# A change to a kernel

A Trainium2 kernel in raw Bass. Each change is traced through the code before it is run; then its result is given, and at the end why.

## The inputs

From the reference program:

~~~python
kernel_name = 'mk_xattn_ffn_d2_seqx_r4_a54dd8'
~~~

The reference program's inputs, by name, type and shape:

~~~text
x: float32 [32, 100, 256]
ctx_1024: float32 [32, 361, 256]
L0_xattn_Wq: float32 [256, 256]
L0_xattn_bq: float32 [256]
L0_xattn_Wk: float32 [256, 256]
L0_xattn_bk: float32 [256]
L0_xattn_Wv: float32 [256, 256]
L0_xattn_bv: float32 [256]
L0_xattn_Wo: float32 [256, 256]
L0_xattn_bo: float32 [256]
L0_ffn_centroids: float32 [8, 256]
L0_ffn_w1: float32 [8, 256, 1024]
L0_ffn_b1: float32 [8, 1024]
L0_ffn_w2: float32 [8, 1024, 256]
L0_ffn_b2: float32 [8, 256]
L0_ffn_gamma: float32 [8, 256]
L0_ffn_beta: float32 [8, 256]
L1_xattn_Wq: float32 [256, 512]
L1_xattn_Wk: float32 [256, 512]
L1_xattn_Wv: float32 [256, 512]
L1_xattn_Wo: float32 [512, 256]
L1_xattn_bo: float32 [256]
L1_ffn_gate_w: float32 [32, 256]
L1_ffn_expert_gate: float32 [32, 128, 256]
L1_ffn_expert_up: float32 [32, 128, 256]
L1_ffn_expert_down: float32 [32, 256, 128]
L1_ffn_shared_gate_w: float32 [128, 256]
L1_ffn_shared_up_w: float32 [128, 256]
L1_ffn_shared_down_w: float32 [256, 128]
~~~

## The kernel

This version passes the check below. Parts that the changes do not touch are left out, as marked.

~~~python
from contextlib import ExitStack
import concourse.bass as bass
from concourse import mybir
F32 = mybir.dt.float32
F32R = mybir.dt.float32r
I32 = mybir.dt.int32
ALU = mybir.AluOpType
ACT = mybir.ActivationFunctionType
AX = mybir.AxisListType
ds = bass.ds
P = 128
NB, S, D = 32, 100, 256
NK = 361
# ... lines 14 to 16 left out
DC = D // P
T = NB * S
E0, F0, FC = 8, 1024, 8
SLOT_TILE = 256
SLOT_SHIFT = 8
N_ST = (T + E0 * (SLOT_TILE - 1)) // SLOT_TILE
SLOTS = N_ST * SLOT_TILE
E1, G1, GE = 32, 8, 4
TOP_G, TOP_K = 4, 8
TT = T // P
EPS = 1e-5
# ... lines 28 to 40 left out
        ins = nc.tensor.matmul(out, x, y, start=first and n == 0, stop=last and n == len(parts) - 1)
    return ins
class Memory:
    in_use = []
    def __init__(self, nc, ctx, stage):
        self.nc, self.ctx, self.stage = nc, ctx, stage
    def sb(self, name, shape, dt=F32):
        return self.ctx.enter_context(self.nc.sbuf_tensor(f"{self.stage}_{name}", shape, dt))
    def ps(self, name, shape=(P, 512)):
        return self.ctx.enter_context(self.nc.psum_tensor(f"{self.stage}_{name}", list(shape), F32))
    def sem(self, name):
        handle = self.nc.alloc_semaphore(name=f"{self.stage}_{name}")
        Memory.in_use.append(handle)
        return handle
# ... lines 55 to 58 left out
def queries_block(nc, lvl, x, q_t, ident, nch, wq_dram, bq_dram, scale, x_dram, q_dram, stats, ident_dram):
    G = 4
    with ExitStack() as ctx:
        m = Memory(nc, ctx, f"q{lvl}")
        wq = m.sb("wq", [P, DC, nch * P])
        bq = m.sb("bq", [P, nch])
        mv = m.sb("mv", [S, NB, 2])
        sd = m.sb("sd", [S, NB])
        rstd = m.sb("rstd", [S, NB])
        xn = [m.sb(f"xn{j}", [S, D]) for j in range(2)]
        xg = [m.sb(f"xg{j}", [P, DC, G * S]) for j in range(2)]
        if q_dram is not None:
            one = m.sb("one", [P, 1])
            q_g = [m.sb(f"q_g{j}", [P, nch, G * S]) for j in range(2)]
            q_s = [[m.sb(f"q_s{j}_{i}", [P, nch, G * S], F32R) for i in range(2)] for j in range(2)]
            q_high, q_low = m.sem("q_high"), m.sem("q_low")
# ... lines 75 to 77 left out
        loaded, stats_done, var_ready, sd_ready, xn_ready, t_done, t_evac, q_done, q_evac = (
            m.sem(n) for n in ("loaded", "stats_done", "var_ready", "sd_ready", "xn_ready",
                               "t_done", "t_evac", "q_done", "q_evac"))
# ... lines 81 to 83 left out
        block = ctx.enter_context(nc.Block())
# ... lines 85 to 106 left out
        def _(pool):
            if q_dram is None:
                return
            nc.gpsimd.memset(one[:, :], 1.0).then_inc(q_low, 1)
            def split(g, half, gp):
                if isinstance(g, int) and g == 0:
                    pool.wait_ge(q_low, 1)
                pool.wait_ge(q_evac, g * nch + nch)
                if not isinstance(g, int) or g >= 2:
                    pool.wait_ge(q_stored[gp], half * 32)
                nc.gpsimd.tensor_tensor(q_s[gp][0][:, :, :], q_g[gp][:, :, :],
                                        one[:, :].unsqueeze(2).to_broadcast([P, nch, G * S]),
                                        ALU.mult).then_inc(q_high, 1)
                pool.wait_ge(q_high, g + 1)
                nc.gpsimd.tensor_tensor(q_s[gp][1][:, :, :], q_g[gp][:, :, :], q_s[gp][0][:, :, :].bitcast(F32),
                                        ALU.subtract).then_inc(q_low, 1)
            peeled(nc.gpsimd, NB // G, split)
        @block.vector
        def _(dve):
# ... lines 126 to 146 left out
            def evacuate(g, half, gp):
                if q_dram is not None and (not isinstance(g, int) or g >= 2):
                    dve.wait_ge(q_low, g)
                for c in range(nch):
                    dve.wait_ge(q_done, g * nch + c + 1)
                    bank = ps_q[(gp * nch + c) % 4]
# ... lines 153 to 166 left out
        def _(act):
            act.wait_ge(var_ready, 1)
            nc.scalar.activation(sd[:, :], sd[:, :], ACT.Sqrt).then_inc(sd_ready, 1)
            def group(g, half, gp):
                if not isinstance(g, int) or g >= 2:
                    act.wait_ge(q_done, (g - 1) * nch)
                for k in range(G):
                    act.wait_ge(t_done, g * G + k + 1)
                    nc.scalar.copy(xg[gp][:, :, k * S:(k + 1) * S],
                                   ps_t[k % 2][:, 0:DC * S].rearrange("p (c s) -> p c s", c=DC)).then_inc(t_evac, 1)
            peeled(nc.scalar, NB // G, group)
        @block.tensor
        def _(pe):
            def project(g, half, gp):
# ... lines 181 to 183 left out
                for c in range(nch):
                    bank = ps_q[(gp * nch + c) % 4]
# ... lines 186 to 203 left out
def attention0_block(nc, x, ident, ctx_dram, wk_dram, wv_dram, wo_dram, bk_dram, bv_dram, bo_dram, q_dram,
                     stats):
    H, PAIRS, DK, VN = 16, 8, 16, 32
# ... lines 207 to 210 left out
    with ExitStack() as ctx:
        m = Memory(nc, ctx, "a0")
        two, three, four = range(2), range(3), range(4)
# ... lines 214 to 255 left out
        block = ctx.enter_context(nc.Block())
        def exists(b):
            return 0 <= b < NB
# ... lines 259 to 295 left out
        def _(pool):
# ... lines 297 to 301 left out
            def split_ctx(b):
                pool.wait_ge(ctx_high, b + 1)
                nc.gpsimd.tensor_tensor(ctx_s[b % 3][1][:, :, :], ctx_t[b % 2][:, :, :],
                                        ctx_s[b % 3][0][:, :, :].bitcast(F32), ALU.subtract).then_inc(ctx_low, 1)
# ... lines 306 to 345 left out
        def _(dve):
# ... lines 347 to 369 left out
            def split_max(b, half):
# ... lines 371 to 374 left out
                at = slice(half * PAIRS, (half + 1) * PAIRS)
# ... lines 376 to 399 left out
            def statistics(b):
                dve.wait_ge(x_ready, b + 1)
                nc.vector.bn_stats(stats[:, b, :], x[:, b, :])
# ... lines 403 to 418 left out
        def _(act):
            act.wait_ge(wk_loaded, 16)
            nc.scalar.copy(wk_s[0][:, :, :], wk_raw[:, :, :]).then_inc(w_high, 1)
            def split_ctx(b):
                act.wait_ge(ctx_loaded[b % 2], 16 * (b // 2 + 1))
                if b >= 3:
                    act.wait_ge(v_done, KC * (b - 2))
                nc.scalar.copy(ctx_s[b % 3][0][:, :, :], ctx_t[b % 2][:, :, :]).then_inc(ctx_high, 1)
# ... lines 427 to 458 left out
            def evacuate_v(b, kc):
# ... lines 460 to 462 left out
                rows = min(P, NK - kc * P)
# ... lines 464 to 486 left out
        def _(pe):
# ... lines 488 to 495 left out
            def project_v(b, kc):
                rows = min(P, NK - kc * P)
# ... lines 498 to 529 left out
            def weighted(b, g):
# ... lines 531 to 535 left out
                for kc in range(KC):
                    rows = min(P, NK - kc * P)
                    for j in four:
                        at = kc * 2 * S + j % 2 * S
# ... lines 540 to 549 left out
            def transpose_out(b):
                pe.wait_ge(o_ready, b + 1)
                rows = o_row[:, :, :].rearrange("p h d -> p (h d)")
# ... lines 553 to 570 left out
            for b in range(-2, NB + 1):
                for s in range(PAIRS):
# ... lines 573 to 599 left out
                    if s == 2 and exists(b - 1):
                        pe.wait_ge(*side_free)
                        unstack(b - 1)
                        side_free = (o_ready, b)
                    if s == 5 and exists(b - 1):
                        pe.wait_ge(*side_free)
                        transpose_out(b - 1)
                        side_free = (ot_ready, b)
                    if s == 7 and exists(b - 1):
# ... lines 609 to 618 stand in the diff
        w_raw = m.sb("w_raw", [P, DC, NCH * P])
        wk_s = [m.sb(f"wk_s{i}", [P, DC, NCH * P], F32R) for i in two]
        wv_s = [m.sb(f"wv_s{i}", [P, DC, NCH * P], F32R) for i in two]
        wo = m.sb("wo", [P, NCH, D])
        bo = m.sb("bo", [S, D])
        ctx_t = [m.sb(f"ctx{j}", [P, DC, NKE]) for j in two]
# ... lines 625 to 630 stand in the diff
        v = [m.sb(f"v{j}", [P, KC, NCH * P]) for j in two]
        neg_max = m.sb("neg_max", [S, 2, H])
        row_sum = m.sb("row_sum", [S, 2, H])
        row_inv = m.sb("row_inv", [S, 2, H])
        prob = [m.sb(f"prob{j}", [S, NKP]) for j in range(6)]
        prob_t = [m.sb(f"prob_t{j}", [P, KC * S]) for j in range(4)]
        o_t = m.sb("o_t", [P, NCH, S])
        ps_s = [m.ps(f"ps_s{j}") for j in three]
        ps_p = [m.ps(f"ps_p{j}") for j in two]
        ps_v = m.ps("ps_v")
# ... lines 641 to 651 stand in the diff
        CLEARED = 10
        block = ctx.enter_context(nc.Block())
        def exists(b):
# ... lines 655 to 660 stand in the diff
        def _(sp):
            def load_ctx(b):
                sp.dma_start(ctx_t[b % 2][:, :, 0:NK], ctx_dram[b]).then_inc(ctx_loaded[b % 2], 16)
# ... lines 664 to 678 stand in the diff
            sp.dma_start(wo[:, :, :], wo_dram).then_inc(loaded, 16)
            sp.dma_start(bo[:, :], bo_dram.partition_broadcast(S)).then_inc(loaded, 16)
            sp.wait_ge(w_low, 1)
            sp.dma_start(w_raw[:, :, :], wv_dram).then_inc(wv_loaded, 16)
            for b in range(-1, NB):
                if exists(b + 1):
                    swap_q(b + 1)
                if exists(b + 3) and b + 3 >= 2:
                    sp.wait_ge(ctx_low, b + 2)
                    load_ctx(b + 3)
                for c in range(NCH):
                    if exists(b + 1):
                        stack_k(b + 1, c)
        @block.gpsimd
        def _(pool):
            for j in two:
                nc.gpsimd.memset(ql[j][:, :, :].bitcast(F32), 0.0).then_inc(cleared, 1)
            def split_ctx(b):
                pool.wait_ge(ctx_high, b + 1)
                nc.gpsimd.tensor_tensor(ctx_s[b % 2][1][:, :, :], ctx_t[b % 2][:, :, :],
                                        ctx_s[b % 2][0][:, :, :].bitcast(F32), ALU.subtract).then_inc(ctx_low, 1)
            def split_w(w_s, n):
                pool.wait_ge(w_high, n + 1)
# ... lines 702 to 716 stand in the diff
                nc.gpsimd.tensor_scalar(prob[n % 6][:, 0:NK], prob[n % 6][:, 0:NK], row_inv[:, b % 2, h:h + 1], None,
# ... lines 718 to 734 stand in the diff
                        split_ctx(b + 2)
        @block.vector
        def _(dve):
            for j in two:
# ... lines 739 to 742 left out
            def reduce(n):
                b, h = n // H, n % H
# ... lines 745 to 747 left out
            def invert(n):
                b, h = n // H, n % H
                dve.wait_ge(p_ready, n + 1)
                if n >= 2 * H:
                    dve.wait_ge(n_ready, n - 2 * H + 1)
                nc.vector.reciprocal(row_inv[:, b % 2, h:h + 1], row_sum[:, b % 2, h:h + 1]).then_inc(inv_ready, 1)
            def copy_transposed(n):
                dve.wait_ge(t_done, n + 1)
# ... lines 756 to 761 stand in the diff
                    dve.wait_ge(k_stacked[(b - 1) % 2], STACKED * ((b - 1) // 2 + 1))
                nc.vector.tensor_tensor(kl[:, c, :], ps_x[c % 2][:, 0:NKE], ks[b % 2][:, c, 0, :].bitcast(F32),
                                        ALU.subtract).then_inc(k_low, 1)
            def evacuate_v(b, kc):
                dve.wait_ge(v_done, KC * b + kc + 1)
                if b >= 2 and kc == 0:
                    dve.wait_ge(pv_done, 4 * (b - 1))
                rows = min(P, NK - kc * P)
                nc.vector.tensor_copy(v[b % 2][0:rows, kc, :], ps_x[(kc + 1) % 2][0:rows, 0:NCH * P]).then_inc(v_ready, 1)
            def add_out(b):
# ... lines 772 to 778 stand in the diff
                        reduce(n)
                    if h == 0 and exists(b):
                        evacuate_v(b, 2)
                    if 1 <= h <= NCH and exists(b + 1):
                        k_lower(b + 1, h - 1)
                    if head_exists(n - 1):
# ... lines 785 to 790 stand in the diff
                        evacuate_v(b + 1, h - 6)
        @block.scalar
        def _(act):
            def split_w(w_s, sem):
                act.wait_ge(sem, 16)
                nc.scalar.copy(w_s[0][:, :, :], w_raw[:, :, :]).then_inc(w_high, 1)
            def split_ctx(b):
                act.wait_ge(ctx_loaded[b % 2], 16 * (b // 2 + 1))
                if b >= 2:
                    act.wait_ge(v_done, KC * (b - 1))
                nc.scalar.copy(ctx_s[b % 2][0][:, :, :], ctx_t[b % 2][:, :, :]).then_inc(ctx_high, 1)
            def probs(n):
                b, h = n // H, n % H
                act.wait_ge(max_ready, n + 1)
                if n >= 6:
                    act.wait_ge(t_done, n - 5)
                if n >= 2 * H:
                    act.wait_ge(inv_ready, n - 2 * H + 1)
                nc.scalar.activation(prob[n % 6][:, 0:NK], ps_s[n % 3][0:S, 0:NK], ACT.Exp, bias=neg_max[:, b % 2, h:h + 1],
                                     accum_out=row_sum[:, b % 2, h:h + 1]).then_inc(p_ready, 1)
            def k_upper(b, c):
                act.wait_ge(k_done, NCH * b + c + 1)
                if b >= 2 and c == 0:
                    act.wait_ge(s_done, (b - 1) * H)
# ... lines 815 to 826 stand in the diff
                nc.scalar.copy(halves(qh[b % 2])[rows, :, j, :], q_sw[b % 2][rows, :, :]).then_inc(q_high, 1)
            def copy_out(b):
                act.wait_ge(pv_done, 4 * b + 4)
                if b >= 1:
                    act.wait_ge(out_done, b)
# ... lines 832 to 840 stand in the diff
                        k_upper(b + 1, h - 1)
                    if head_exists(n):
                        probs(n)
                    if h == 0 and exists(b + 1):
# ... lines 845 to 847 left out
                    if h == 4 and exists(b + 2):
                        split_ctx(b + 2)
# ... lines 850 to 852 left out
        def _(pe):
            def scores(n):
                b, h = n // H, n % H
                if h == 0:
                    pe.wait_ge(k_stacked[b % 2], STACKED * (b // 2 + 1))
                    pe.wait_ge(q_low, 2 * b + 2)
                    pe.wait_ge(q_high, 4 * b + 4)
                if n >= 3:
                    pe.wait_ge(p_ready, n - 2)
                for i, q in enumerate((qh, ql)):
# ... lines 863 to 872 stand in the diff
                ins.then_inc(t_done, 1)
            def weighted(n):
                b, p = n // H, n % H // 2
                if p == 0:
                    pe.wait_ge(v_ready, KC * (b + 1))
                    if b >= 1:
                        pe.wait_ge(o_ready, b)
                pe.wait_ge(t_ready, n + 2)
                for kc in range(KC):
                    rows = min(P, NK - kc * P)
                    for j in two:
                        ins = nc.tensor.matmul(ps_v[64 * j:64 * j + DK, p * S:(p + 1) * S],
                                               v[b % 2][0:rows, kc, (2 * p + j) * DK:(2 * p + j + 1) * DK],
                                               prob_t[(n + j) % 4][0:rows, kc * S:(kc + 1) * S],
                                               start=(kc == 0), stop=(kc == KC - 1))
                ins.then_inc(pv_done, 1)
            def project_k(b, c):
# ... lines 890 to 895 left out
                elif c >= 2:
                    pe.wait_ge(k_low, NCH * b + c - 1)
# ... lines 898 to 901 left out
            def project_out(b):
                pe.wait_ge(o_ready, b + 1)
                if exists(b + 2):
                    pe.wait_ge(k_low, NCH * (b + 2) + 3)
                for c in range(NCH):
                    ins = nc.tensor.matmul(ps_x[0][0:S, 0:D], o_t[:, c, :], wo[:, c, :], start=(c == 0),
                                           stop=(c == NCH - 1))
                ins.then_inc(out_done, 1)
            def project_v(b, kc):
                if kc == 0:
                    pe.wait_ge(k_low, NCH * b + 4)
                elif kc == 1:
                    pe.wait_ge(k_low, NCH * b + 3)
                    if b >= 2:
                        pe.wait_ge(x_ready, b - 1)
                else:
                    pe.wait_ge(v_ready, KC * b + 1)
                rows = min(P, NK - kc * P)
                for k in range(DC):
                    ins = split_product(nc, ps_x[(kc + 1) % 2][0:rows, 0:NCH * P],
                                        [t[:, k, kc * P:kc * P + rows] for t in ctx_s[b % 2]],
# ... lines 923 to 935 stand in the diff
                        weighted(n - PV_LAG)
                    if h < NCH and exists(b + 1):
                        project_k(b + 1, h)
                    if h == 4 and exists(b - 1):
# ... lines 940 to 942 left out
def variances(nc, dve, n, stats, mv, sd, stats_done, stats_before, var_ready):
    for b in range(n):
        last = nc.vector.bn_aggr(mv[:, b, :], stats[:, b, :])
    last.then_inc(stats_done, 1)
    dve.wait_ge(stats_done, stats_before + 1)
    nc.vector.tensor_scalar_add(sd[:, :], mv[:, :, 1], EPS).then_inc(var_ready, 1)
class ExpertWeights:
    def __init__(self, nc, ctx, tile_expert, w1_dram, w2_dram):
        m = Memory(nc, ctx, "w0")
        self.nc, self.tile_expert, self.w1_dram, self.w2_dram = nc, tile_expert, w1_dram, w2_dram
        two = range(2)
# ... lines 954 to 957 left out
        self.w_high, self.w_low = m.sem("w_high"), m.sem("w_low")
        self.w1_loaded = [m.sem(f"w1_loaded{j}") for j in two]
        self.w2_loaded = [m.sem(f"w2_loaded{j}") for j in two]
# ... lines 961 to 972 left out
    def high_parts(self, weight, parts):
        for w, high in zip(self.pieces(weight), self.pieces(parts[0])):
            self.nc.scalar.copy(high, w).then_inc(self.w_high, 1)
    def low_parts(self, engine, tensor_tensor, count, weight, parts):
        for i, (w, high, low) in enumerate(zip(self.pieces(weight), self.pieces(parts[0]), self.pieces(parts[1]))):
            engine.wait_ge(self.w_high, count + i + 1)
            tensor_tensor(low, w, high.bitcast(F32), ALU.subtract).then_inc(self.w_low, 1)
def route_block(nc, weights, x, stats, alpha, slot, tile_expert, ident, xs_dram, cent_dram, tri_dram, prio_dram, starts_dram):
    G = 4
    NG = NB // G
    with ExitStack() as ctx:
# ... lines 984 to 994 left out
        mv = m.sb("mv", [S, NB, 2])
        sd = m.sb("sd", [S, NB])
        rstd = m.sb("rstd", [S, NB])
# ... lines 998 to 1002 left out
        before = m.sb("before", [S, E0, NB])
# ... lines 1004 to 1020 left out
        block = ctx.enter_context(nc.Block())
# ... lines 1022 to 1029 left out
        def _(sp):
            sp.dma_start(cent[:, :, :], cent_dram).then_inc(loaded, 16)
            sp.dma_start(tri[:, :], tri_dram).then_inc(loaded, 16)
            sp.dma_start(prio[:, :], prio_dram.partition_broadcast(S)).then_inc(loaded, 16)
            sp.dma_start(starts[:, :], starts_dram.rearrange("(o n) -> o n", o=1)).then_inc(loaded, 16)
            sp.wait_ge(zero_set, 1)
            zv = xs_dram.rearrange("(q p r) d -> q p (r d)", q=4, p=P)
            for k in range(4):
                sp.dma_start(zv[k], zero[:, :, :].rearrange("p r d -> p (r d)")).then_inc(zeroed, 16)
            sp.wait_ge(slot_ready, 1)
            e = weights.expert(0)
            weights.load_w1(e, 0)
            weights.load_w2(e, 0)
            weights.load_w1(weights.expert(1), 1)
        @block.gpsimd
        def _(pool):
            nc.gpsimd.memset(zero[:, :, :], 0.0).then_inc(zero_set, 1)
            def add_f(g, half, p):
                pool.wait_ge(f_ready, g * G + G)
                nc.gpsimd.tensor_tensor(some(x, g), some(x, g), some(f, g), ALU.add).then_inc(x_ready, 1)
            unrolled(add_f)
            pool.wait_ge(zeroed, 64)
            pool.wait_ge(slot_ready, 1)
            for b in range(NB):
                pool.wait_ge(xh_ready, b + 1)
                nc.gpsimd.indirect_dma_start(
                    out=xs_dram, out_offset=bass.IndirectOffsetOnAxis(ap=slot[:, b:b + 1], axis=0),
                    in_=f[:, b, :], in_offset=None, bounds_check=SLOTS - 1).then_inc(scattered, 16)
            pool.wait_ge(scattered, 16 * NB)
# ... lines 1059 to 1205 left out
def experts0_block(nc, weights, ident, xs_dram, ys_dram, affine_dram, b2_dram):
    H2 = SLOT_TILE // P
    UG = FC // 4
    with ExitStack() as ctx:
        m = Memory(nc, ctx, "e0")
        two = range(2)
# ... lines 1212 to 1224 left out
        (t_done, h_ready, u_done, hid_ready, hid_high, hid_low, y_done, y_ready) = (
            m.sem(n) for n in ("t_done", "h_ready", "u_done", "hid_ready", "hid_high", "hid_low",
                               "y_done", "y_ready"))
# ... lines 1228 to 1230 left out
        block = ctx.enter_context(nc.Block())
        def later(j, n):
            return not isinstance(j, int) or j >= n
        def exists(j):
            return not isinstance(j, int) or j < N_ST
# ... lines 1236 to 1275 left out
        def _(pool):
            def tile(j, half, p):
                if exists(j + 1):
                    weights.low_parts(pool, nc.gpsimd.tensor_tensor, j * 4 + 6, w2[1 - p], w2_s[1 - p])
                if exists(j + 2):
                    weights.low_parts(pool, nc.gpsimd.tensor_tensor, j * 4 + 8, w1[p], w1_s[p])
                pool.wait_ge(y_ready, (j + 1) * H2)
                pool.dma_start(ys_dram[ds(j * SLOT_TILE, SLOT_TILE), :].rearrange("(s p) d -> p s d", p=P),
                               y[p][:, :, :]).then_inc(stored[p], 16)
            peeled(nc.gpsimd, N_ST, tile)
            for p in two:
                pool.wait_ge(stored[p], 16 * N_ST // 2)
# ... lines 1288 to 1329 left out
        def _(act):
            def split(j, half, p, which):
                weight, parts, loaded = ((w1[p], w1_s[p], w1_loaded[p]), (w2[p], w2_s[p], w2_loaded[p]))[which]
# ... lines 1333 to 1359 left out
        def _(pe):
            def transposes(j, half, p):
# ... lines 1362 to 1368 left out
                ins.then_inc(t_done, 1)
# ... lines 1370 to 1395 left out
                if exists(j + 2):
                    transposes(j + 2, half + 1, p)
                down(j, p)
            transposes(0, 0, 0)
# ... lines 1400 to 1433 stand in the diff
    with ExitStack() as ctx:
        m = Memory(nc, ctx, "tk")
        gate = m.sb("gate", [P, DC, E1])
        lower = m.sb("lower", [P, G1 * G1])
        stats = m.sb("stats", [P, TT, 6])
        mv = m.sb("mv", [P, TT, 2])
        sd = m.sb("sd", [P, TT])
        rstd = m.sb("rstd", [P, TT])
        xn = [m.sb(f"xn{j}", [P, D]) for j in range(R)]
# ... lines 1443 to 1447 left out
        same = m.sb("same", [P, TT, G1, G1])
# ... lines 1449 to 1456 left out
        (loaded, x_loaded, stats_done, var_ready, sd_ready, xn_ready, t_done, high_ready,
         low_ready, l_done, l_ready, score_ready, chain) = (
            m.sem(n) for n in ("loaded", "x_loaded", "stats_done", "var_ready", "sd_ready",
                               "xn_ready", "t_done", "high_ready", "low_ready", "l_done", "l_ready",
                               "score_ready", "chain"))
        block = ctx.enter_context(nc.Block())
        @block.sync
        def _(sp):
            sp.dma_start(x3_dram.rearrange("(b s) d -> s b d", s=S), x[:, :, :]).then_inc(x_loaded, 16)
            sp.dma_start(gate[:, :, :], gate_dram).then_inc(loaded, 16)
            sp.dma_start(lower[:, :], lower_dram.partition_broadcast(P)).then_inc(loaded, 16)
            sp.wait_ge(x_loaded, 16)
            sp.dma_start(acc[:, :, :], x3_dram.rearrange("(t p) d -> p t d", p=P)).then_inc(x_loaded, 16)
# ... lines 1470 to 1528 left out
        def _(pool):
            for k in range(TT):
                pool.wait_ge(high_ready, 2 * k + 2)
                at = slice(k * P, (k + 1) * P)
                nc.gpsimd.tensor_tensor(x_s[1][:, :, at], xf[k % R][:, :, :], x_s[0][:, :, at].bitcast(F32),
                                        ALU.subtract).then_inc(low_ready, 1)
        @block.scalar
        def _(act):
            act.wait_ge(var_ready, 1)
            nc.scalar.activation(sd[:, :], sd[:, :], ACT.Sqrt).then_inc(sd_ready, 1)
            for k in range(TT):
                act.wait_ge(t_done, k + 1)
                if k >= R:
                    act.wait_ge(l_done, k + 1 - R)
                    act.wait_ge(low_ready, k + 1 - R)
                src = ps_t[k % R][:, 0:DC * P].rearrange("p (c s) -> p c s", c=DC)
                nc.scalar.copy(xf[k % R][:, :, :], src).then_inc(high_ready, 1)
                nc.scalar.copy(x_s[0][:, :, k * P:(k + 1) * P], src).then_inc(high_ready, 1)
            act.wait_ge(l_ready, 2)
            nc.scalar.activation(score[:, :, :].rearrange("p t e -> p (t e)"),
                                 logit[:, :, :].rearrange("p t e -> p (t e)"), ACT.Sigmoid).then_inc(score_ready, 1)
# ... lines 1550 to 1571 left out
def experts1_block(nc, acc, x_s, comb, w_dram, out_dram):
# ... lines 1573 to 1577 left out
    with ExitStack() as ctx:
        m = Memory(nc, ctx, "e1")
        two = range(2)
# ... lines 1581 to 1594 left out
        block = ctx.enter_context(nc.Block())
# ... lines 1596 to 1602 left out
        def _(sp):
            def load(e, half, p):
                if later(e, 2):
                    sp.wait_ge(w_low, e - 1)
                sp.dma_start(w[p][:, :], w_dram[ds(e, 1)].rearrange("o p n -> p (o n)")).then_inc(w_loaded[p], 16)
            peeled(nc.sync, NE, load)
            out = out_dram.rearrange("(t p) d -> p t d", p=P)
            for u in range(NU):
                end = START[u] + UNITS[u]
                sp.wait_ge(acc_ready, (NE - 1) * TT + end)
                sp.dma_start(out[:, START[u]:end, :], acc[:, START[u]:end, :]).then_inc(stored, 16)
            sp.wait_ge(stored, 16 * NU)
        @block.gpsimd
        def _(pool):
            def split_w(e, p):
                pool.wait_ge(w_high, e + 1)
                nc.gpsimd.tensor_tensor(w_s[p][1][:, :], w[p][:, :], w_s[p][0][:, :].bitcast(F32),
                                        ALU.subtract).then_inc(w_low, 1)
            def expert(e, half, p):
                for u in range(NU):
                    n, q = e * NU + u, (p * NU + u) % 2
                    cols = UNITS[u] * P
                    pool.wait_ge(hid_high, n + 1)
                    nc.gpsimd.tensor_tensor(hid_s[q][1][:, 0:cols], hid[q][:, 0:cols],
                                            hid_s[q][0][:, 0:cols].bitcast(F32), ALU.subtract).then_inc(hid_low, 1)
                    if u == SPLIT_W and not (isinstance(e, int) and e == NE - 1):
                        split_w(e + 1, 1 - p)
            split_w(0, 0)
            peeled(nc.gpsimd, NE, expert)
# ... lines 1632 to 1660 left out
        def _(act):
# ... lines 1662 to 1666 left out
            def expert(e, half, p):
                for u in range(NU):
# ... lines 1669 to 1679 left out
                    nc.scalar.copy(hid_s[q][0][:, 0:cols], hid[q][:, 0:cols]).then_inc(hid_high, 1)
# ... lines 1681 to 1685 left out
        def _(pe):
            def down(e, p, u):
                q = (p * NU + u) % 2
                pe.wait_ge(hid_low, e * NU + u + 1)
                for k in range(UNITS[u]):
                    t = START[u] + k
                    at = before(e, u)
                    while at and UNITS[at[1]] <= k:
                        at = before(*at)
                    if at:
                        pe.wait_ge(acc_ready, at[0] * TT + START[at[1]] + k + 1)
                    split_product(nc, ps_d[k][:, 0:D], [h[:, k * P:(k + 1) * P] for h in hid_s[q]],
                                  [v[:, 2 * DC * P:] for v in w_s[p]], True, True).then_inc(d_done, 1)
            def expert(e, half, p):
                pe.wait_ge(w_low, e + 1)
                for u in range(NU):
                    n, q = e * NU + u, (p * NU + u) % 2
                    cols, t0 = UNITS[u] * P, START[u] * P
                    for k, (bank, sem_done) in enumerate(((ps_g[q], g_done), (ps_u[q], u_done))):
                        if not isinstance(n, int) or n >= 2:
                            pe.wait_ge((s_ready, hid_ready)[k], n - 1)
                        for c in range(DC):
                            o = (k * DC + c) * P
                            ins = split_product(nc, bank[:, 0:cols], [v[:, o:o + P] for v in w_s[p]],
# ... lines 1710 to 1716 left out
def program(nc, a):
    xs_dram = nc.dram_tensor("sorted_in", [SLOTS, D], F32).ap()
    ys_dram = nc.dram_tensor("sorted_out", [SLOTS, D], F32).ap()
    x3_dram = nc.dram_tensor("x3", [T, D], F32).ap()
    q_dram = nc.dram_tensor("q_parts", [2, D, T], F32).ap()
    with ExitStack() as ctx:
        m = Memory(nc, ctx, "all")
# ... lines 1724 to 1729 stand in the diff
                         stats)
# ... lines 1731 to 1747 stand in the diff
        tokens_block(nc, x, acc, x_s, comb, ident, x3_dram, a["gate"], a["lower"])
        experts1_block(nc, acc, x_s, comb, a["we1"], a["out"].rearrange("b s d -> (b s) d"))
def kernel(**inputs):
    import numpy as np
# ... lines 1752 to 1756 left out
    def column(v):
        return np.ascontiguousarray(np.asarray(v).reshape(-1, P).T)
# ... lines 1759 to 1794 left out
~~~

## The check

Each version is built for the chip and then run in the instruction-level simulator with its race detector on. The run must end, and the outputs must be finite and agree with the reference within bounds. A version can fail by a data race, a semaphore race, a deadlock, NaN or inf, wrong values, a read of memory that it has not written, or a refusal by the build. The simulator fills memory that was never written with NaN and refuses most reads of bytes that still belong to an earlier tile.

## Change 1, to the kernel above

~~~diff
--- before.py
+++ after.py
@@ -609,10 +609,11 @@
                         pe.wait_ge(*side_free)
                         project_out(b - 1)
                         side_free = (x_ready, b)
-def attention1_block(nc, x, q_t, ident, ctx_dram, wk_dram, wv_dram, wo_dram, bo_dram):
+def attention1_block(nc, x, ident, stats, alpha, slot, ys_dram, ctx_dram, wq_dram, wk_dram, wv_dram, wo_dram, bo_dram):
     H, DK, NCH = 8, 64, 4
     STACKED = 16 * 8
     T_LAG, PV_LAG = 3, 5
+    Q_AT, SCALE = 304, 64 ** -0.5
     with ExitStack() as ctx:
         m = Memory(nc, ctx, "a1")
         two, three = range(2), range(3)
@@ -625,6 +626,15 @@
         ctx_s = [[m.sb(f"ctx{j}_s{i}", [P, DC, NKE], F32R) for i in two] for j in two]
         kl = m.sb("kl", [P, NCH, NKE], F32R)
         ks = [m.sb(f"ks{j}", [P, NCH, 2, NKE], F32R) for j in two]
+        wq = m.sb("wq", [P, DC, NCH * P])
+        y = [m.sb(f"y{j}", [S, D]) for j in three]
+        mv = [m.sb(f"mv{j}", [S, 2]) for j in two]
+        var = [m.sb(f"var{j}", [S, 1]) for j in two]
+        minus_half = m.sb("minus_half", [S, 1])
+        rstd = [m.sb(f"rstd{j}", [S, 1]) for j in two]
+        xn = [m.sb(f"xn{j}", [S, D]) for j in two]
+        xg = [m.sb(f"xg{j}", [P, DC, 2, S]) for j in two]
+        q_t = [m.sb(f"q_t{j}", [P, NCH, 2 * S]) for j in two]
         q_sw = [m.sb(f"q_sw{j}", [P, NCH, S]) for j in two]
         qh = [m.sb(f"qh{j}", [P, H, S], F32R) for j in two]
         ql = [m.sb(f"ql{j}", [P, H, S], F32R) for j in two]
@@ -641,11 +651,14 @@
         ps_x = [m.ps(f"ps_x{j}") for j in two]
         (wk_loaded, wv_loaded, loaded, cleared, w_high, w_low, ctx_high, ctx_low, q_high, q_low, k_done, k_high, k_low,
          v_done, v_ready, s_done, max_ready, p_ready, inv_ready, n_ready, t_done, t_ready, pv_done, o_ready, out_done,
-         xb_ready, x_ready) = (
+         xb_ready, x_ready, combined, stats_done, aggregated, var_ready, rstd_ready, xn_ready, xt_done, xt_ready, qp_done,
+         qp_ready, halves_set) = (
             m.sem(n) for n in
             ("wk_loaded", "wv_loaded", "loaded", "cleared", "w_high", "w_low", "ctx_high", "ctx_low", "q_high", "q_low",
              "k_done", "k_high", "k_low", "v_done", "v_ready", "s_done", "max_ready", "p_ready", "inv_ready", "n_ready",
-             "t_done", "t_ready", "pv_done", "o_ready", "out_done", "xb_ready", "x_ready"))
+             "t_done", "t_ready", "pv_done", "o_ready", "out_done", "xb_ready", "x_ready", "combined", "stats_done", "aggregated", "var_ready",
+             "rstd_ready", "xn_ready", "xt_done", "xt_ready", "qp_done", "qp_ready", "halves_set"))
+        gathered = [m.sem(f"gathered{j}") for j in three]
         ctx_loaded = [m.sem(f"ctx_loaded{j}") for j in two]
         k_stacked = [m.sem(f"k_stacked{j}") for j in two]
         q_swapped = [m.sem(f"q_swapped{j}") for j in two]
@@ -655,6 +668,10 @@
             return 0 <= b < NB
         def head_exists(n):
             return 0 <= n < NB * H
+        def group_exists(b):
+            return b % 2 == 0 and exists(b + 2)
+        def of_batch(b):
+            return slice(b % 2 * S, (b % 2 + 1) * S)
         def halves(tile):
             return tile[:, :, :].rearrange("p (c j) s -> p c j s", j=2)
         @block.sync
@@ -664,15 +681,17 @@
             def swap_q(b):
                 if b >= 2:
                     sp.wait_ge(q_high, 4 * (b - 1))
-                at = slice(b * S, (b + 1) * S)
-                sp.dma_start(q_sw[b % 2][64:128, :, :], q_t[0:64, :, at]).then_inc(q_swapped[b % 2], 16)
-                sp.dma_start(q_sw[b % 2][0:64, :, :], q_t[64:128, :, at]).then_inc(q_swapped[b % 2], 16)
+                sp.wait_ge(qp_ready, NCH * (b // 2 + 1))
+                q = q_t[b // 2 % 2]
+                sp.dma_start(q_sw[b % 2][64:128, :, :], q[0:64, :, of_batch(b)]).then_inc(q_swapped[b % 2], 16)
+                sp.dma_start(q_sw[b % 2][0:64, :, :], q[64:128, :, of_batch(b)]).then_inc(q_swapped[b % 2], 16)
             def stack_k(b, c):
                 sp.wait_ge(k_low, NCH * b + c + 1)
                 sp.dma_start(ks[b % 2][64:128, c, 0, :].bitcast(F32), kl[0:64, c, :].bitcast(F32)
                              ).then_inc(k_stacked[b % 2], 16)
                 sp.dma_start(ks[b % 2][0:64, c, 1, :].bitcast(F32), kl[64:128, c, :].bitcast(F32)
                              ).then_inc(k_stacked[b % 2], 16)
+            sp.dma_start(wq[:, :, :], wq_dram).then_inc(loaded, 16)
             sp.dma_start(w_raw[:, :, :], wk_dram).then_inc(wk_loaded, 16)
             load_ctx(0)
             load_ctx(1)
@@ -702,15 +721,26 @@
                 nc.gpsimd.tensor_tensor(w_s[1][:, :, :], w_raw[:, :, :], w_s[0][:, :, :].bitcast(F32),
                                         ALU.subtract).then_inc(w_low, 1)
             def split_q(b):
-                at = slice(b * S, (b + 1) * S)
                 pool.wait_ge(q_high, 4 * b + 2)
                 if b >= 2:
                     pool.wait_ge(s_done, (b - 1) * H)
                 for j in two:
                     rows = slice(64 * j, 64 * j + 64)
-                    nc.gpsimd.tensor_tensor(halves(ql[b % 2])[rows, :, j, :], q_t[rows, :, at],
+                    nc.gpsimd.tensor_tensor(halves(ql[b % 2])[rows, :, j, :], q_t[b // 2 % 2][rows, :, of_batch(b)],
                                             halves(qh[b % 2])[rows, :, j, :].bitcast(F32), ALU.subtract).then_inc(q_low, 1)
                     pool.wait_ge(q_low, 2 * b + j + 1)
+            def gather(b):
+                if b >= 3:
+                    pool.wait_ge(combined, b - 2)
+                nc.gpsimd.indirect_dma_start(
+                    out=y[b % 3][:, :], out_offset=None, in_=ys_dram,
+                    in_offset=bass.IndirectOffsetOnAxis(ap=slot[:, b:b + 1], axis=0),
+                    bounds_check=SLOTS - 1).then_inc(gathered[b % 3], 16)
+            def invert_deviation(b):
+                pool.wait_ge(var_ready, b + 1)
+                if b >= 2:
+                    pool.wait_ge(xn_ready, b - 1)
+                nc.gpsimd.tensor_tensor(rstd[b % 2][:, :], var[b % 2][:, :], minus_half[:, :], ALU.pow).then_inc(rstd_ready, 1)
             def normalise(n):
                 b, h = n // H, n % H
                 pool.wait_ge(inv_ready, n + 1)
@@ -718,17 +748,24 @@
                                         ALU.mult).then_inc(n_ready, 1)
             def add_bo(b):
                 nc.gpsimd.tensor_tensor(x[:, b, :], x[:, b, :], bo[:, :], ALU.add).then_inc(xb_ready, 1)
+            gather(0)
+            gather(1)
+            nc.gpsimd.memset(minus_half[:, :], -0.5).then_inc(halves_set, 1)
+            pool.wait_ge(halves_set, 1)
             split_w(wk_s, 0)
-            split_ctx(0)
             split_w(wv_s, 1)
-            pool.wait_ge(loaded, 32)
-            for b in range(-1, NB + 1):
+            pool.wait_ge(loaded, 48)
+            for b in range(-4, NB + 1):
                 for h in range(H):
                     n = b * H + h
                     if head_exists(n - 1):
                         normalise(n - 1)
                     if h == 1 and exists(b + 1):
                         split_q(b + 1)
+                    if h == 2 and exists(b + 6):
+                        gather(b + 6)
+                    if h == 3 and exists(b + 4):
+                        invert_deviation(b + 4)
                     if h == 3 and exists(b - 1):
                         add_bo(b - 1)
                     if h == 5 and exists(b + 2):
@@ -756,6 +793,37 @@
                 if n >= 4:
                     dve.wait_ge(pv_done, (n - 4) // 2 + 1)
                 nc.vector.tensor_copy(prob_t[n % 4][:, :], ps_p[n % 2][:, 0:KC * S]).then_inc(t_ready, 1)
+            def combine(b):
+                dve.wait_ge(gathered[b % 3], 16 * (b // 3 + 1))
+                nc.vector.scalar_tensor_tensor(x[:, b, :], y[b % 3][:, :], alpha[:, b:b + 1], x[:, b, :], ALU.mult,
+                                               ALU.add).then_inc(combined, 1)
+            def statistics(b):
+                dve.wait_ge(combined, b + 1)
+                nc.vector.bn_stats(stats[:, b, :], x[:, b, :]).then_inc(stats_done, 1)
+            def deviation(b):
+                dve.wait_ge(stats_done, b + 1)
+                if b >= 2:
+                    dve.wait_ge(xn_ready, b - 1)
+                nc.vector.bn_aggr(mv[b % 2][:, :], stats[:, b, :]).then_inc(aggregated, 1)
+                dve.wait_ge(aggregated, b + 1)
+                nc.vector.tensor_scalar_add(var[b % 2][:, :], mv[b % 2][:, 1:2], EPS).then_inc(var_ready, 1)
+            def layer_norm(b):
+                dve.wait_ge(rstd_ready, b + 1)
+                if b >= 2:
+                    dve.wait_ge(xt_done, b - 1)
+                nc.vector.tensor_scalar(xn[b % 2][:, :], x[:, b, :], mv[b % 2][:, 0:1], rstd[b % 2][:, :],
+                                        ALU.subtract, ALU.mult).then_inc(xn_ready, 1)
+            def copy_normed(b, bank):
+                dve.wait_ge(xt_done, b + 1)
+                nc.vector.tensor_copy(xg[b // 2 % 2][:, :, b % 2, :],
+                                      bank[:, Q_AT:Q_AT + DC * S].rearrange("p (c s) -> p c s", c=DC)).then_inc(xt_ready, 1)
+            def copy_q(g, c, bank):
+                dve.wait_ge(qp_done, NCH * g + c + 1)
+                if g >= 2 and c == 0:
+                    dve.wait_ge(q_low, 2 * (2 * g - 2))
+                    dve.wait_ge(q_high, 4 * (2 * g - 2))
+                nc.vector.tensor_scalar(q_t[g % 2][:, c, :], bank[:, Q_AT:Q_AT + 2 * S], SCALE, None,
+                                        ALU.mult).then_inc(qp_ready, 1)
             def k_lower(b, c):
                 dve.wait_ge(k_high, NCH * b + c + 1)
                 if b >= 1 and c == 0:
@@ -772,7 +840,7 @@
                 dve.wait_ge(out_done, b + 1)
                 dve.wait_ge(xb_ready, b + 1)
                 nc.vector.tensor_tensor(x[:, b, :], ps_x[0][0:S, 0:D], x[:, b, :], ALU.add).then_inc(x_ready, 1)
-            for b in range(-1, NB + 1):
+            for b in range(-4, NB + 1):
                 for h in range(H):
                     n = b * H + h
                     if head_exists(n):
@@ -785,6 +853,20 @@
                         invert(n - 1)
                     if head_exists(n - T_LAG):
                         copy_transposed(n - T_LAG)
+                    bank = ps_p[(n - T_LAG) % 2]
+                    if h < NCH and group_exists(b):
+                        copy_q(b // 2 + 1, h, bank)
+                    if exists(b + 4):
+                        if h == 0:
+                            combine(b + 4)
+                        if h == 1:
+                            statistics(b + 4)
+                        if h == 2:
+                            deviation(b + 4)
+                        if h == 4:
+                            layer_norm(b + 4)
+                        if h == 5:
+                            copy_normed(b + 4, bank)
                     if h == 5 and exists(b - 1):
                         add_out(b - 1)
                     if h >= 6 and exists(b + 1):
@@ -815,12 +897,13 @@
                 nc.scalar.copy(ks[b % 2][:, c, :, :], ps_x[c % 2][:, 0:NKE].unsqueeze(1).to_broadcast([P, 2, NKE])
                                ).then_inc(k_high, 1)
             def own_q(b):
-                at = slice(b * S, (b + 1) * S)
+                act.wait_ge(qp_ready, NCH * (b // 2 + 1))
                 if b >= 2:
                     act.wait_ge(s_done, (b - 1) * H)
                 for j in two:
                     rows = slice(64 * j, 64 * j + 64)
-                    nc.scalar.copy(halves(qh[b % 2])[rows, :, j, :], q_t[rows, :, at]).then_inc(q_high, 1)
+                    nc.scalar.copy(halves(qh[b % 2])[rows, :, j, :], q_t[b // 2 % 2][rows, :, of_batch(b)]
+                                   ).then_inc(q_high, 1)
             def swapped_q(b, j):
                 act.wait_ge(q_swapped[b % 2], 32 * (b // 2 + 1))
                 rows = slice(64 - 64 * j, 128 - 64 * j)
@@ -832,9 +915,8 @@
                 nc.scalar.copy(o_t[:, :, :].rearrange("p c s -> p (c s)"), ps_v[:, 0:NCH * S]).then_inc(o_ready, 1)
             split_w(wk_s, wk_loaded)
             act.wait_ge(cleared, CLEARED)
-            split_ctx(0)
             split_w(wv_s, wv_loaded)
-            for b in range(-1, NB + 1):
+            for b in range(-4, NB + 1):
                 for h in range(H):
                     n = b * H + h
                     if 1 <= h <= NCH and exists(b + 1):
@@ -863,10 +945,28 @@
                     ins = nc.tensor.matmul(ps_s[n % 3][0:S, 0:NKE], q[b % 2][:, h, :], ks[b % 2][:, h // 2, h % 2, :],
                                            start=(i == 0), stop=(i == 1))
                 ins.then_inc(s_done, 1)
+            def bank_free(n):
+                if n >= 2:
+                    pe.wait_ge(t_ready, n - 1)
+            def transpose_normed(b, bank):
+                pe.wait_ge(xn_ready, b + 1)
+                if b >= 4 and b % 2 == 0:
+                    pe.wait_ge(qp_done, NCH * (b // 2 - 1))
+                for c in range(DC):
+                    ins = nc.tensor.transpose(bank[:, Q_AT + c * S:Q_AT + (c + 1) * S], xn[b % 2][:, c * P:(c + 1) * P],
+                                              ident[0:S, 0:S])
+                ins.then_inc(xt_done, 1)
+            def project_q(g, c, bank):
+                pe.wait_ge(xt_ready, 2 * g + 2)
+                if c >= 2:
+                    pe.wait_ge(qp_ready, NCH * g + c - 1)
+                for k in range(DC):
+                    ins = nc.tensor.matmul(bank[:, Q_AT:Q_AT + 2 * S], wq[:, k, c * P:(c + 1) * P],
+                                           xg[g % 2][:, k, :, :].rearrange("p b s -> p (b s)"), start=(k == 0),
+                                           stop=(k == DC - 1))
+                ins.then_inc(qp_done, 1)
             def transpose(n):
                 pe.wait_ge(n_ready, n + 1)
-                if n >= 2:
-                    pe.wait_ge(t_ready, n - 1)
                 for kc in range(KC):
                     ins = nc.tensor.transpose(ps_p[n % 2][:, kc * S:(kc + 1) * S], prob[n % 6][:, kc * P:(kc + 1) * P],
                                               ident[0:S, 0:S])
@@ -923,13 +1023,23 @@
                                         [w[:, k, :] for w in wv_s], k == 0, k == DC - 1)
                 ins.then_inc(v_done, 1)
             pe.wait_ge(cleared, CLEARED)
-            pe.wait_ge(loaded, 32)
+            pe.wait_ge(loaded, 48)
             pe.wait_ge(w_low, 2)
-            for b in range(-1, NB + 1):
+            for b in range(-4, NB + 1):
                 for h in range(H):
                     n = b * H + h
                     if head_exists(n):
                         scores(n)
+                    bank = ps_p[(n - T_LAG) % 2]
+                    bank_free(min(n - T_LAG, NB * H - 1))
+                    if h < NCH and group_exists(b):
+                        project_q(b // 2 + 1, h, bank)
+                    if h in (4, 5) and group_exists(b):
+                        pe.wait_ge(qp_ready, NCH * (b // 2 + 1) + h - 1)
+                    if h == 5 and exists(b + 4):
+                        transpose_normed(b + 4, bank)
+                    if h == 7 and exists(b + 4):
+                        pe.wait_ge(xt_ready, b + 5)
                     if head_exists(n - T_LAG):
                         transpose(n - T_LAG)
                     if h % 2 == 1 and head_exists(n - PV_LAG):
@@ -1400,34 +1510,6 @@
             transposes(1, 0, 1)
             up(0, 0)
             peeled(nc.tensor, N_ST, tile)
-def combine_block(nc, x, stats, alpha, slot, ys_dram):
-    NG = 4
-    with ExitStack() as ctx:
-        m = Memory(nc, ctx, "cb")
-        y = m.sb("y", [S, NB, D])
-        x_ready = m.sem("x_ready")
-        gathered = [m.sem(f"gathered{j}") for j in range(NG)]
-        block = ctx.enter_context(nc.Block())
-        @block.gpsimd
-        def _(pool):
-            for b in range(NB):
-                nc.gpsimd.indirect_dma_start(
-                    out=y[:, b, :], out_offset=None, in_=ys_dram,
-                    in_offset=bass.IndirectOffsetOnAxis(ap=slot[:, b:b + 1], axis=0),
-                    bounds_check=SLOTS - 1).then_inc(gathered[b // (NB // NG)], 16)
-        @block.vector
-        def _(dve):
-            def statistics(b):
-                dve.wait_ge(x_ready, b + 1)
-                nc.vector.bn_stats(stats[:, b, :], x[:, b, :])
-            for j in range(NG):
-                dve.wait_ge(gathered[j], 16 * NB // NG)
-                for b in range(j * NB // NG, (j + 1) * NB // NG):
-                    nc.vector.scalar_tensor_tensor(x[:, b, :], y[:, b, :], alpha[:, b:b + 1], x[:, b, :], ALU.mult,
-                                                   ALU.add).then_inc(x_ready, 1)
-                    if b:
-                        statistics(b - 1)
-            statistics(NB - 1)
 def tokens_block(nc, x, acc, x_s, comb, ident, x3_dram, gate_dram, lower_dram):
     R = 4
     LT = 512 // E1
@@ -1724,6 +1806,8 @@
         ident = m.sb("ident", [P, P])
         x = m.sb("x", [S, NB, D])
         stats = m.sb("stats", [S, NB, 6])
+        alpha = m.sb("alpha", [S, NB])
+        slot = m.sb("slot", [S, NB], I32)
         queries_block(nc, 0, x, None, ident, 2, a["wq0"], a["bq0"], 16 ** -0.5, a["x"], q_dram, stats,
                       a["ident"])
         attention0_block(nc, x, ident, a["ctx"], a["wk0"], a["wv0"], a["wo0"], a["bk0"], a["bv0"], a["bo0"], q_dram,
@@ -1731,17 +1815,12 @@
         recycle(nc)
         with ExitStack() as c:
             mr = Memory(nc, c, "r")
-            alpha = mr.sb("alpha", [S, NB])
-            slot = mr.sb("slot", [S, NB], I32)
             tile_expert = mr.sb("tile_expert", [1, N_ST], I32)
             weights = ExpertWeights(nc, c, tile_expert, a["w1"], a["w2"])
             route_block(nc, weights, x, stats, alpha, slot, tile_expert, ident, xs_dram, a["cent"], a["tri"], a["prio"], a["starts"])
             experts0_block(nc, weights, ident, xs_dram, ys_dram, a["affine"], a["b2"])
-            combine_block(nc, x, stats, alpha, slot, ys_dram)
-        with ExitStack() as c:
-            q_t = Memory(nc, c, "l1").sb("q_t", [P, 4, T])
-            queries_block(nc, 1, x, q_t, ident, 4, a["wq1"], None, 64 ** -0.5, None, None, stats, None)
-            attention1_block(nc, x, q_t, ident, a["ctx"], a["wk1"], a["wv1"], a["wo1"], a["bo1"])
+        attention1_block(nc, x, ident, stats, alpha, slot, ys_dram, a["ctx"], a["wq1"], a["wk1"], a["wv1"], a["wo1"],
+                         a["bo1"])
         acc = m.sb("acc", [P, TT, D])
         x_s = [m.sb(f"x_s{i}", [P, DC, T], F32R) for i in range(2)]
         comb = m.sb("comb", [P, E1 + 1, TT])
~~~

### Trace

1. Hunks in the diff's order.
- Signature gains stats, alpha, slot, ys_dram and wq; Q_AT=304 and SCALE appear.
- New SBUF: wq, y×3, mv, var, minus_half, rstd, xn, xg and q_t×2.
- Eleven new semaphores plus gathered×3.
- group_exists and of_batch are added.
- Sync: `swap_q` waits on qp_ready and reads q_t[b//2%2]; wq is loaded on `loaded`.
- Pool: gather and invert_deviation are added, split_ctx(0) leaves the prologue, `loaded` becomes 48, loops start at -4.
- Vector: combine, statistics, deviation, layer_norm, copy_normed and copy_q are added.
- Scalar: own_q waits on qp_ready; split_ctx(0) leaves its prologue.
- PE: bank_free, transpose_normed and project_q share ps_p.
- combine_block and the level-1 queries_block call go; alpha and slot move to the outer scope.

2. Names and space. The left tuple gains 11 names and the string tuple gains the same 11 in the same order. New bytes per partition: wq 4096, y 3072, xn 2048, xg 2·2·2·100·4=3200, q_t 2·4·200·4=6400, plus small ones, about 19 KB. The removed q_t was 4·3200·4=51200 and was live in the same block, so the block shrinks. alpha and slot cost 128 bytes each everywhere else. Semaphores: 14 added, against 5 in cb and at least 9 in the level-1 queries. No new PSUM tensor: 3+2+1+2=8 banks.

3. Startup. Does anything hang once split_ctx(0) moves? Sync issues wq, wk, ctx0, ctx1, wo and bo, then waits w_low≥1. Scalar splits wk, pool answers, wv is loaded, and w_low reaches 2. No step there needs ctx_low. In the loop, scalar at b=-2, h=4 runs split_ctx(0) and pool follows at h=5; b=-1 does batch 1. Sync's `load_ctx(2)` waits ctx_low≥1, which b=-2 supplies. `loaded` totals 3·16=48. CLEARED stays 10, since the new memset increments halves_set instead.

4. Gather ring. gather(0) and gather(1) come first; b=-4, h=2 issues gather(2). gather(3) at b=-3 waits combined≥1, supplied by combine(0) at b=-4, h=0. A middle trip, gather(12) at b=6, waits 10, which is batch 9, combined at b=5. combine(b) waits 16·(b//3+1) on its own slot's semaphore, and the next gather into that slot is issued only after that combine, so no two in-flight DMAs share a count. slot and alpha come from route_block, and ys_dram stores are awaited by `pool.wait_ge(stored[p], 16 * N_ST // 2)`.

5. Normalisation on one engine. The Trainium skill says same-engine read-after-write on Vector needs a wait. combine to statistics: `combined, b + 1`. bn_stats to bn_aggr: `stats_done`. bn_aggr to the add: `aggregated`. Reuse by parity: mv and var are rewritten after xn_ready≥b-1, meaning layer_norm(b-2) is finished; that itself waited rstd_ready, so pool's read of var is finished too. rstd waits xn_ready b-1; xn waits xt_done b-1. minus_half is written and awaited. Two pointer scalars in layer_norm are both fp32, as required. Whether GpSimd takes ALU.pow the Trainium skill does not say; its operands are SBUF, fp32 and on equal partitions.

6. Does add_bo on pool race with reads of x? add_bo(b) occurs at iteration b+1. By then layer_norm(b) has passed through xn_ready, transposition, qp_ready and q_high, on which pool's split_q waited. That chain also covers batches 30 and 31, whose later invert_deviation does not exist.

7. PSUM bank sharing. Columns 0:300 hold head transposes and 304:504 hold query work, within 512 fp32. A PE write beside a Vector read in the same bank is a collision even at disjoint columns, so the order matters. At trip h the bank has parity of h-3.
- Old head copy: `bank_free` waits t_ready n-4, so copy_transposed(n-5) is finished before any write.
- Group 1, b=0: h=0 bank 1, h=1 bank 0, h=2 bank 1 waits qp_ready 5 (c=0 copied), h=3 bank 0 waits 6, h=4 waits 7 (c=2 copied), h=5 waits 8 (c=3 copied).
- Normed transpose at h=5 in bank 0: the next use is h=7, which waits xt_ready b+5. h=6 uses bank 1, cleared at h=4.
- Same trip: transpose(n-3) follows project_q in the same bank. Could Vector run copy_q during it? On Vector copy_transposed(n-3) precedes copy_q, and it waits t_done for that transpose.
- In the prologue no head transpose exists, and the h+2 waits alone cover it. At b=-3 and b=-1 no query projection exists.
- End: min(n-3, 255) at b=32 waits at most 254, and 256 copies occur.

8. Accumulation flags: start=(k==0) clears the whole bank's bits, but no other accumulation group is open in ps_p; transposes do not accumulate. project_q finishes with k=1 before the head transpose.

9. xg and q_t reuse. copy_normed(4) writes xg[0], last read by project_q(0); transpose_normed(4) waits qp_done 4·(2-1)=4. Odd batches follow on PE. project_q(0) at b=-2 waits xt_ready 2, both batches copied at b=-4 and -3. copy_q(g=2) at b=2 waits q_low 4 and q_high 8: batches 0 and 1 split and swapped, including sync's reads, since the later q_high increments follow q_swapped. Batch 1 is handled at b=0, so the wait is reachable. The last group is g=15 at b=28, for batches 30 and 31. q_t rows and columns match the old layout with of_batch.

10. Cycles between engines. PE h=2 needs Vector's h=0 copy_q, which needs PE's h=0 transpose. PE h=5 needs qp_ready from Vector h=3 and xn_ready from Vector h=4. Vector h=4 needs rstd from pool h=3, behind normalise(n-1), which needs Vector's h=3 invert. Pool's split_q at h=1 needs scalar's own_q of a group finished earlier: batch 2 at b=1, group 1 done at b=0. PE h=7 needs Vector h=5 copy_normed, placed before add_out and needing only PE h=5. No wait points forward. The exact trips of own_q, swapped_q and project_v are in omitted lines; project_v(b+1, 2) needs v_ready from Vector h=6, which itself needs nothing later from PE.

11. Shapes and values. Transpose output is [128,100] at 304+c·100, the copy reads "(c s)" and writes [P,DC,S], and the moving operand is [P,200] ordered (b s). SCALE is applied on evacuation, and the old call passed no bias. pow(var+EPS, -0.5) is finite.

12. Weighing. No fault is found. The riskiest access is project_q/transpose_normed writing ps_p beside Vector reads; it is closed by `bank_free`, the qp_ready waits at h=2..5 and `pe.wait_ge(xt_ready, b + 5)` at h=7. What remains uncertain is pow on pool and the omitted lines. The forecast is a pass.

Verdict before the run: it passes the check (chance of passing: 81 in 100).

### Result

The version failed with a data race.

~~~text
RaceCondition: Serialization hazard (Pool instruction with Q7 core 4 reading SBUF partitions 64-79 then Pool instruction with Q7 core 0 reading SBUF partitions 64-79): the earlier instruction completes at semaphore $177 >= 32 and engine Pool has only waited for $177 >= 16 when the current instruction issues; two Q7 cores both reading, or both writing, the same 16 SBUF partitions at the same time can corrupt data and hang the Pool engine (seen on trn2 hardware). Make the Pool engine wait for the earlier instruction's completion before it issues the current one.
Earlier instruction:
I-14064 :  PL DMACopy out=[dt.float32@a1_y0_set:[[256, 100], [1, 256]]] in=[dt.float32@sorted_out_set:[[256, 5120], [1, 256]], dt.int32@all_slot_set+3:[[32, 100], [1, 1]], R[Pool_val_5119_14062]] queue=qPoolDynamic mode=Copy oob_is_err=True cce_op=AluOpType.bypass single_packet=False ant_dge_precooked=False  update:S[a1_gathered0]+=16
Current instruction:
I-14079 :  PL TensorTensor wait:S[a1_q_low]>=1 out=[dt.float32r@a1_ql0_set+51300:[[800, 64], [200, 4], [1, 100]]] in=[dt.float32@a1_q_t0_set+51200:[[800, 64], [200, 4], [1, 100]], dt.float32@a1_qh0_set+51300:[[800, 64], [200, 4], [1, 100]]] op=AluOpType.subtract  update:S[a1_q_low]++1
~~~

## Trying a fix

The earlier instruction is `gather(3)`: slot column 3 into y0, finishing at gathered0 >= 32. Its core 4 reads `slot` partitions 64-79. The current one is `split_q(0)` with j=1, starting at partition 64, so core 0 reads the same partitions. `gather(3)` issues at b=-3; `split_q(0)` runs at b=-1, h=1. The added `gather` calls set it off. Pool's `combined` wait in `gather(3)` proves only `gather(0)`, count 16; the q_low wait covers compute, not DMA. `invert_deviation(b+2)` precedes `split_q(b)` and proves gathers through b+2, while for batch 0 gathers 3 and 4 remain open. The repair tried here puts Pool waits on gathers b+3 and b+4 before the partition-64 instruction. Placing them in `split_q` leaves other Pool work free to overlap gathers; no other printed Pool compute in this block starts off partition 0.

~~~diff
--- before.py
+++ after.py
@@ -722,4 +722,7 @@
                                         ALU.subtract).then_inc(w_low, 1)
             def split_q(b):
+                for g in (b + 3, b + 4):
+                    if exists(g):
+                        pool.wait_ge(gathered[g % 3], 16 * (g // 3 + 1))
                 pool.wait_ge(q_high, 4 * b + 2)
                 if b >= 2:
~~~

For batch 0 the waits are gathered0 >= 32 and gathered1 >= 32, both for gathers already issued, so neither can block forever. The next gather into either slot is issued by Pool after them, which keeps the counts unambiguous. At the end `exists` drops missing batches. After j=1 the q_low wait protects the following gather. No memory or semaphore is added. The remaining risk is a second fault that this one hid, perhaps around left-out lines. Chance of passing: 77 in 100.

The patched version passed the check.

The run confirms that with Pool's two waits at the head of `split_q` the check finds neither this hazard nor a second fault; the patched version was not run on a chip. The patch cures the fault and keeps the change's ring of gathers. It gives up overlap: the j=0 subtraction, which starts at partition 0, now waits as well. Waits just before j=1, or one after each issue in `gather`, are other possible places, neither tested.

## Why change 1 failed

In a Pool compute instruction the Q7 cores are counted from the operand's start partition, so an operand that starts at 64 gives its rows to other cores than a gather whose offsets start at partition 0. The message shows this, with core 0 on partitions 64-79, and says that the hazard was seen on trn2 hardware. Before the change `combine_block` held the gathers and its Vector code waited for all of them, so none was open when `split_q` ran. On a chip the overlap could corrupt data or hang Pool; the failing version was not run there.

The trace in hindsight. Step 4 was right in what it stated but too narrow in scope. It followed each gather through its y slot, its semaphore and the sources of its data, concluded that "no two in-flight DMAs share a count", and never listed which Pool instructions run while a gather is still open. Step 10 did place `split_q` at h=1, but only to look for cycles. Step 5 noted "equal partitions" among the operands of the new pow, which holds within `split_q` too; it did not ask whether `rows = slice(64 * j, 64 * j + 64)` starts at another partition than a gather still in flight. Step 12 then left the doubt with pow and the omitted lines, while the fault lay in printed Pool code.

The diff showed it: `gather(b + 6)` at h == 2, `split_q(b + 1)` at h == 1 of the next trip, and no direct Pool wait on `gathered`. The Trainium skill's GPSIMD page also warns that consecutive Pool instructions are not a barrier between cores.

The shifted rows stood in the passing kernel too, where the attention block's printed Pool code issued no DMA. The counts in steps 2, 4, 7 and 9 hold on recount.

To carry over. When a change moves Pool-issued indirect DMAs among Pool compute, list for each Pool instruction the earlier Pool instructions, gathers or compute, that may still be in flight. Where two different Q7 cores would both read, or both write, the same 16 partitions, as an operand that starts at partition 64 can cause, find a Pool wait, direct or through another semaphore, or an explicit drain on Pool, that proves the earlier instruction complete; for a wait on a gather that means its full count.
